# A change to a kernel

A Trainium2 kernel in raw Bass. Each change is traced through the code before it is run; then its result is given, and at the end why.

## The inputs

From the reference program:

~~~python
kernel_name = 'mk_gnn_preln_d4_gnn_r64_4281f3'
~~~

The reference program's inputs, by name, type and shape:

~~~text
x: float32 [100000, 64]
src: int32 [50000]
dst: int32 [50000]
edge_attr_16: float32 [50000, 16]
edge_type_4: int32 [50000]
edge_weight1: float32 [50000, 1]
node_type_2: int32 [100000]
L0_gnn_w1_l: float32 [64, 128]
L0_gnn_w1_r: float32 [64, 128]
L0_gnn_w1_e: float32 [1, 128]
L0_gnn_att1: float32 [8, 16]
L0_gnn_b1: float32 [128]
L0_gnn_w2_l: float32 [128, 128]
L0_gnn_w2_r: float32 [128, 128]
L0_gnn_w2_e: float32 [1, 128]
L0_gnn_att2: float32 [2, 64]
L0_gnn_b2: float32 [64]
L0_gnn_wc: float32 [64, 64]
L0_gnn_bc: float32 [64]
L0_gnn_ln_g: float32 [64]
L0_gnn_ln_b: float32 [64]
L0_gnn_wr: float32 [64, 64]
L0_gnn_br: float32 [64]
L0_gnn_lnr_g: float32 [64]
L0_gnn_lnr_b: float32 [64]
L1_gnn_W: float32 [64, 64]
L1_gnn_a: float32 [1, 128]
L2_gnn_weight: float32 [8, 64, 64]
L2_gnn_w_comp: float32 [16, 8]
L2_gnn_bias: float32 [1, 64]
L3_gnn_W_l: float32 [64, 64]
L3_gnn_b_l: float32 [64]
L3_gnn_W_r: float32 [64, 64]
L3_gnn_b_r: float32 [64]
L3_gnn_W_e: float32 [16, 64]
L3_gnn_att: float32 [4, 16]
L3_gnn_bias: float32 [64]
L3_gnn_gamma: float32 [64]
L3_gnn_beta: float32 [64]
~~~

## The kernel

This version passes the check below. Parts that the changes do not touch are left out, as marked.

~~~python
from contextlib import ExitStack
import concourse.bass as bass
from concourse import mybir
ALU = mybir.AluOpType
ACT = mybir.ActivationFunctionType
F32 = mybir.dt.float32
I32 = mybir.dt.int32
BF16 = mybir.dt.bfloat16
X = mybir.AxisListType.X
P = 128
N, D = 100000, 64
E = 50000
CH = 512
J = CH // P
NCH = -(-E // CH)
EP = NCH * CH
EF = EP // P
U = 2
# ... lines 19 to 21 left out
SKIP = 1 << 20
NTAB = -(-N // P)
EPS = 1e-5
SLOPE = 0.2
SORTED = 1 << (E - 1).bit_length()
SF = SORTED // P
SLAST = E - (P - 1) * EF
HALF = N // 2
# ... lines 30 to 32 left out
XW = D + 2
FAR = 1 << 23
class Chain:
    def __init__(self, eng, sem, per_step):
        self.eng, self.sem, self.per = eng, sem, per_step
    def at(self, it):
        self.base, self.n = it * self.per, 0
    def __call__(self, ins):
        self.n += 1
        ins.then_inc(self.sem, 1)
        self.eng.wait_ge(self.sem, self.base + self.n)
    def done(self):
        assert self.n == self.per, (self.n, self.per)
def steps(eng, body, last=NIT):
# ... lines 47 to 49 left out
def hold(eng, turn, *waits):
    for sem, value in waits:
        eng.wait_ge(sem, value)
        eng.sem_inc(turn, 1)
# ... lines 54 to 65 left out
def line_of_two(dram, n, parts):
    return dram[bass.ds(n * 2 * CH, 2 * CH)].unsqueeze(0).partition_broadcast(parts)
# ... lines 68 to 71 left out
def line(dram, n, parts):
    return dram[bass.ds(n * CH, CH)].unsqueeze(0).partition_broadcast(parts)
# ... lines 74 to 77 left out
    last = (alike or total) // slots * slots
# ... lines 79 to 99 left out
def bcast(ap, n):
    return ap.unsqueeze(2).to_broadcast([ap.shape[0], ap.shape[1], n])
class Mem:
    def __init__(self, nc, ctx, tag):
        self.nc, self.ctx, self.tag = nc, ctx, tag
        self.semaphores = []
        ctx.callback(self.close)
    def close(self):
        if self.semaphores:
            self.nc.clear_and_free_semaphores(self.semaphores)
            self.nc.all_engine_barrier()
    def sb(self, name, shape, dt=F32):
        return self.ctx.enter_context(self.nc.sbuf_tensor(f"{self.tag}_{name}", shape, dt))
    def ps(self, name, shape, dt=F32):
        return self.ctx.enter_context(self.nc.psum_tensor(f"{self.tag}_{name}", shape, dt))
    def sem(self, name):
        self.semaphores.append(self.nc.alloc_semaphore(f"{self.tag}_{name}"))
        return self.semaphores[-1]
    def sems(self, name, n=U):
        return [self.sem(f"{name}{i}") for i in range(n)]
# ... lines 120 to 125 stand in the diff
        ewp = m.sb("ewp", [P, EF])
        etp = m.sb("etp", [P, EF], I32)
        fp = m.sb("fp", [P, EF])
        fc = m.sb("fc", [P, EF])
        fn = m.sb("fn", [P, EF])
        st = m.sb("st", [P, EF])
        keep = m.sb("keep", [P, EF])
        en = m.sb("en", [P, EF])
# ... lines 134 to 140 stand in the diff
        ones = m.sb("ones", [2, CH * 7])
        minus = m.sb("minus", [1, 1])
        beyond = m.sb("beyond", [1, EP - E], I32)
        ewb = [m.sb(f"ewb{i}", [P, EF], BF16) for i in range(3)]
# ... lines 145 to 151 stand in the diff
        counted = m.sb("counted", [P, EF], I32)
        s_ab, s_iota, s_p5, s_pe, s_end = (m.sem(x) for x in "ab iota p5 pe end".split())
        pw = m.ps("pw", [P, P])
        pt = m.ps("pt", [D, D])
        pf = m.ps("pf", [P, 2, P])
        wrow = m.sb("wrow", [1, 2 * P])
        wparts = [m.sb(f"wpart{i}", [1, 2 * P], BF16) for i in range(3)]
        wrest = [m.sb(f"wrest{i}", [1, 2 * P]) for i in range(2)]
        s_ch, s_parts, s_wr = m.sem("ch"), m.sem("parts"), m.sem("wr")
        s_sc = m.sems("sc", 4)
        s_id = m.sem("id")
        key = [m.sb(f"key{i}", [P, SF]) for i in range(2)]
        pay = [m.sb(f"pay{i}", [P, SF]) for i in range(2)]
        tmp = [m.sb(f"tmp{i}", [P, SF // 2]) for i in range(3)]
        sign = m.sb("sign", [P, SF])
        bits = m.sb("bits", [P, SF], I32)
        gray = m.sb("gray", [P, SF], I32)
        place = m.sb("place", [P, SF], I32)
        srcs = m.sb("srcs", [P, SF], I32)
        eid = m.sb("eid", [P, SF], I32)
        bk, bp = m.ps("bk", [P, SF]), m.ps("bp", [P, SF])
        full = E // SF
        s_sort, s_seed, s_cl, s_ld, s_tq, s_tp, s_tr, sorted_, s_so, s_ids = (
            m.sem(x) for x in "sort seed cl ld tq tp tr sorted so ids".split())
        lp = T["XL"].rearrange("n w -> (n w)").unsqueeze(1)
        block = ctx.enter_context(nc.Block())
        merges = range(1, SORTED.bit_length())
        inner = SF.bit_length() - 1
        turns = [k for k in merges if k > inner]
        def current_at_turns():
            cur, out = 0, []
            for k in merges:
                if k > inner:
                    out.append(cur)
                    cur = (cur + k - inner) % 2
                    out.append(cur)
                cur = (cur + min(k, inner)) % 2
            return out
        @block.vector
        def _(dve):
# ... lines 192 to 197 stand in the diff
            nc.vector.memset(beyond[:, :], SKIP)
            nc.vector.memset(ewp[:, :], 0.0)
            nc.vector.memset(etp[:, :], 0)
            nc.vector.memset(eap[:, :], 0.0)
            nc.vector.memset(ones[:, :], 1.0)
            for t, v in ((C["ident"], 0.0), (C["att1b"], 0.0),
# ... lines 204 to 212 stand in the diff
            ch(nc.vector.tensor_copy(fn[:, :], dstn[:, :]))
            nc.vector.tensor_tensor(keep[:, :], fp[:, :], fc[:, :], ALU.is_equal)
# ... lines 215 to 224 stand in the diff
            ch(nc.vector.tensor_tensor(en[:, :], en[:, :], t1[:, :], ALU.mult))
            three_parts(nc, ch, ewp, ewb, rest)
            v = nc.vector
            ch = Chain(dve, s_sort, 0)
            ch.at(0)
            dve.wait_ge(s_seed, 1)
            ch(v.tensor_scalar(gray[:, :], place[:, :], 1, None, ALU.logical_shift_right))
            ch(v.tensor_tensor(gray[:, :], gray[:, :], place[:, :], ALU.bitwise_xor))
            dve.wait_ge(s_ld, 16 * 2)
            dve.wait_ge(pads, 1)
            ch(v.tensor_scalar(pay[0][:, :], srcs[:, :], -float(HALF), None, ALU.add))
            v.tensor_scalar(sign[:, :], pay[0][:, :], 0.0, None, ALU.is_lt)
            ch(v.tensor_scalar(pay[1][:, :], pay[0][:, :], -1.0, float(LEAST - 1), ALU.mult, ALU.add))
            ch(v.scalar_tensor_tensor(bits[:, :], pay[0][:, :], float(LEAST), pay[1][:, :], ALU.add, ALU.max))
            v.tensor_scalar(srcs[:, :], place[:, :], (1 << LOWBITS) - 1, None, ALU.bitwise_and)
            ch(v.tensor_scalar(bits[:, :], bits[:, :], LOWBITS, None, ALU.logical_shift_left))
            v.tensor_scalar(sign[:, :], sign[:, :], -2.0, 1.0, ALU.mult, ALU.add)
            ch(v.tensor_tensor(bits[:, :], bits[:, :], srcs[:, :], ALU.bitwise_or))
            ch(v.tensor_tensor(key[0][:, :], bits[:, :].bitcast(F32), sign[:, :], ALU.mult))
# ... lines 244 to 247 left out
            def exchange_packed(cur, d):
                (ka, kb), (lo, hi) = halves(key[cur], d), halves(key[1 - cur], d)
                v.tensor_tensor(lo, ka, kb, ALU.min)
# ... lines 251 to 264 left out
            def unpack(cur):
                packed = key[cur][:, :].bitcast(I32)
# ... lines 267 to 297 left out
            ch = Chain(dve, s_ch, 1 + PART_OPS)
# ... lines 299 to 302 left out
            for name, heads, again in (("att1", 8, 1), ("att2", 2, 1), ("att3", 4, 2)):
                att = C[name + "b"]
                rows_ = att.shape[0]
                width = P // (heads * again)
                for g in range(again):
                    v.tensor_copy(C[name + "r"][:, :].rearrange("p (g h c) -> p g h c", g=again, c=width)[:, g, :, :],
                                  bcast(att[:, :], width))
            for q in range(2):
                last = v.tensor_copy(ab[:, q, :], C["a1"][:, q:q + 1].to_broadcast([D, P]))
            last.then_inc(s_ab, 1)
            dve.wait_ge(s_iota, 1)
            v.tensor_copy(C["count"][:, :], counted[:, :])
            v.tensor_scalar(p5[:, :], pi[:, :], 5, None, ALU.logical_shift_right).then_inc(s_p5, 1)
            dve.wait_ge(s_p5, 1)
            for q in range(2):
                v.tensor_scalar(C["relp"][:, q:q + 1], p5[:, :], float(4 * q), None, ALU.add)
            dve.wait_ge(s_pe, 1)
            v.tensor_copy(C["wb"][:, :], pw[:, :])
            v.tensor_copy(C["w1t"][0:D, :], pt[:, :])
            v.tensor_copy(C["wft"][:, :, :], pf[:, :, :]).then_inc(s_end, 1)
# ... lines 323 to 344 stand in the diff
        @block.sync
        def _(sp):
            sp.wait_ge(pads, 1)
            def padded(dst, src, before=0):
                lo = EF - before
                if before == 1:
                    sp.dma_start(dst[0:1, 1:EF], src[0:lo].unsqueeze(0)).then_inc(loads, 16)
                    sp.dma_start(dst[1:P - 1, :], src[lo:lo + (P - 2) * EF].rearrange("(p f) -> p f", f=EF)).then_inc(loads, 16)
                    left = E - lo - (P - 2) * EF
                    sp.dma_start(dst[P - 1:P, 0:left], src[E - left:E].unsqueeze(0)).then_inc(loads, 16)
                else:
                    full = (P - 1) * EF
                    s0 = -before
# ... lines 358 to 378 stand in the diff
                              (T["KEEP"], keep), (T["ENDM"], en), (T["ET"], etf)):
                sp.dma_start(full(dram), sbt[:, :]).then_inc(stores, 16)
                n += 16
            for row in range(9):
                sp.dma_start(full(T["EWP"][row]), ewb[row % 3][:, :]).then_inc(stores, 16)
                n += 16
            sp.dma_start(T["EA"][0:16, 0:E], a["edge_attr_t"]).then_inc(stores, 16)
            sp.dma_start(T["EA"][0:16, E:EP], eap[0:16, :]).then_inc(stores, 16)
            n += 32
            sp.dma_start(T["EA"][16:18, :].rearrange("a (b c) -> a b c", c=CH * 7),
                         ones[:, :].unsqueeze(1).to_broadcast([2, NCH // 7, CH * 7])).then_inc(stores, 16)
            n += 16
            sp.dma_start(T["RANK"][E:EP].unsqueeze(0), beyond[:, :]).then_inc(stores, 16)
            sp.dma_start(T["SSRC"][0:1].unsqueeze(0), minus[:, :]).then_inc(stores, 16)
            n += 32
            sp.wait_ge(sorted_, 1)
            sp.dma_start(T["SSRC"][1:1 + SORTED].rearrange("(p f) -> p f", p=P), key[0][:, :]).then_inc(s_so, 16)
            sp.dma_start(T["EID"].rearrange("(p f) -> p f", p=P), eid[:, :]).then_inc(s_so, 16)
            sp.wait_ge(s_so, 32)
            sp.wait_ge(s_ch, 1 + PART_OPS)
            for l, name in enumerate(("we1p", "we2p")):
                for row in range(9):
                    sp.dma_start(C[name][row:row + 1, :], wparts[row // 3][0:1, l * P:(l + 1) * P]).then_inc(s_parts, 16)
            sp.wait_ge(s_parts, 16 * 18)
            sp.wait_ge(s_ids, 64)
            sp.wait_ge(stores, n)
        @block.scalar
        def _(act):
            act.wait_ge(pads, 1)
# ... lines 408 to 414 stand in the diff
                return 1
            loads_ += load(C["wz1"][0:64, :], a["L0_gnn_w1_l"])
            loads_ += load(C["wz1"][64:128, :], a["L0_gnn_w1_r"])
            loads_ += load(C["we1"][:, :], a["L0_gnn_w1_e"])
            loads_ += load(C["wl2"][:, :], a["L0_gnn_w2_l"])
            loads_ += load(C["wr2"][:, :], a["L0_gnn_w2_r"])
            loads_ += load(C["we2"][:, :], a["L0_gnn_w2_e"])
            loads_ += load(C["wz3"][0:64, 0:D], a["L3_gnn_W_l"])
            loads_ += load(C["wz3"][0:64, D:P], a["L3_gnn_W_l"])
            loads_ += load(C["wz3"][64:128, 0:D], a["L3_gnn_W_r"])
            loads_ += load(C["we3"][0:16, 0:D], a["L3_gnn_W_e"])
            loads_ += load(C["we3"][16:17, 0:D], a["L3_gnn_b_l"].unsqueeze(0))
            loads_ += load(C["we3"][17:18, 0:D], a["L3_gnn_b_r"].unsqueeze(0))
            loads_ += load(C["b1"][:, :], a["L0_gnn_b1"].unsqueeze(1))
            loads_ += load(C["b2"][:, :], a["L0_gnn_b2"].unsqueeze(1))
            loads_ += load(C["bl3"][:, :], a["L3_gnn_b_l"].unsqueeze(1))
            loads_ += load(C["b1row"][:, :], a["L0_gnn_b1"].unsqueeze(0))
            for name, of in (("lng", "L0_gnn_ln_g"), ("lnb", "L0_gnn_ln_b"), ("lrg", "L0_gnn_lnr_g"), ("lrb", "L0_gnn_lnr_b"),
                              ("gamma", "L3_gnn_gamma"), ("beta", "L3_gnn_beta"), ("bias3", "L3_gnn_bias")):
                loads_ += load(C[name][:, :], a[of].unsqueeze(0).partition_broadcast(P))
            loads_ += load(C["bias2"][:, :], a["L2_gnn_bias"].partition_broadcast(P))
            for name, w, b in (("wca", "L0_gnn_wc", "L0_gnn_bc"), ("wra", "L0_gnn_wr", "L0_gnn_br")):
                loads_ += load(C[name][0:D, :], a[w])
                loads_ += load(C[name][D:D + 1, :], a[b].unsqueeze(0))
            loads_ += load(C["w1"][:, :], a["L1_gnn_W"])
            for q in range(2):
                loads_ += load(C["a1"][:, q:q + 1], a["L1_gnn_a"][0, q * D:(q + 1) * D].unsqueeze(1))
# ... lines 442 to 448 left out
            for name, of, H, W in (("att1b", "L0_gnn_att1", 8, 16), ("att2b", "L0_gnn_att2", 2, 64), ("att3b", "L3_gnn_att", 4, 16)):
                for h in range(H):
                    loads_ += load(C[name][h * W:(h + 1) * W, h:h + 1], a[of][h].unsqueeze(1))
            for n, cur in enumerate(current_at_turns()):
                act.wait_ge(s_tp, n + 1)
                last = nc.scalar.activation(key[cur][:, :], bk[:, :], ACT.Copy)
                if n // 2 + 1 == len(turns):
                    last = nc.scalar.activation(pay[cur][:, :], bp[:, :], ACT.Copy)
                last.then_inc(s_tr, 1)
            act.wait_ge(wl, 16 * loads_)
            act.sem_inc(s_wr, 1)
        @block.tensor
        def _(pe):
            pe.wait_ge(s_id, 1)
            for n, cur in enumerate(current_at_turns()):
                pe.wait_ge(s_tq, n + 1)
                for tile_, bank in ((key[cur], bk), (pay[cur], bp))[:2 if n // 2 + 1 == len(turns) else 1]:
                    for b in range(SF // P):
                        last = nc.tensor.transpose(bank[:, b * P:(b + 1) * P], tile_[:, b * P:(b + 1) * P], C["ident"][:, :])
                last.then_inc(s_tp, 1)
            pe.wait_ge(s_ab, 1)
            for q in range(2):
                nc.tensor.matmul(pw[:, q * D:(q + 1) * D], ab[:, q, :], C["w1"][:, :], start=True, stop=True)
            nc.tensor.transpose(pt[:, :], C["w1"][:, :], C["ident"][0:D, 0:D])
# ... lines 473 to 478 stand in the diff
PART_OPS = 5
def three_parts(nc, ch, x, parts, rest):
    v = nc.vector
    ch(v.tensor_copy(parts[0][:, :], x[:, :]))
    ch(v.tensor_tensor(rest[0][:, :], x[:, :], parts[0][:, :], ALU.subtract))
    ch(v.tensor_copy(parts[1][:, :], rest[0][:, :]))
    ch(v.tensor_tensor(rest[1][:, :], rest[0][:, :], parts[1][:, :], ALU.subtract))
    ch(v.tensor_copy(parts[2][:, :], rest[1][:, :]))
def positions_block(nc, T):
    with ExitStack() as ctx:
        m = Mem(nc, ctx, "po")
        full = lambda t: t.rearrange("(p f) -> p f", f=EF)
        kind = [m.sb(f"kind{i}", [P, EF], I32) for i in range(2)]
        et, ks, rel = (m.sb(x, [P, EF]) for x in ("et", "ks", "rel"))
        s_ld, s_done, s_st = (m.sem(x) for x in "ld done st".split())
        block = ctx.enter_context(nc.Block())
        @block.sync
        def _(sp):
            for t, name in ((kind[0], "KSRC"), (kind[1], "KDST"), (et, "ET")):
# ... lines 498 to 509 left out
ROOT_SEED = float(0x5F300000 + (1 << 23))
# ... lines 511 to 514 left out
        last = nc.vector.bn_stats(bn[:, g, :], x[:, g, :])
    return last
def norm_factors(nc, ch, bn, sm, ready):
# ... lines 518 to 525 left out
    ch(v.tensor_scalar(b3.bitcast(I32), b1.bitcast(I32), -0.5, ROOT_SEED, ALU.mult, ALU.add))
# ... lines 527 to 533 left out
def gat_block(nc, a, T, C, tag, H, R, wide):
    with ExitStack() as ctx:
# ... lines 536 to 542 left out
        xg = [m.sb(f"xg{k}", [P, J, 2, XW if tag == "a" else W]) for k in slots]
# ... lines 544 to 566 left out
        if tag == "a":
            kind = [m.sb(f"kind{k}", [P, 2, J], I32) for k in slots]
            s_gst = m.sems("gst", SL)
        if tag == "g":
            em = [m.sb(f"em{k}", [P, J]) for k in slots]
            s_em = m.sems("em", SL)
# ... lines 573 to 575 left out
        s_g, s_xb, s_ext, s_ends, s_st, s_xst = (m.sems(x, SL) for x in "g xb ext ends st xst".split())
        s_ps = m.sem("ps")
        names = "gap sq bs bc ln hn hT h z zs zt xl s ed ex den rec sum o div oE turn pturn spturn clear chz ch1 ch3 ch4 tail at"
        S = {n: m.sem(n) for n in names.split()}
        block = ctx.enter_context(nc.Block())
        split = lambda t: t.rearrange("r (p j) -> r p j", j=J)
        table = T[{"a": "XL", "b": "H1", "g": "D3"}[tag]]
        NG = 16 * J * 2
# ... lines 584 to 586 left out
        def _(sp):
            def stored(n, k, q, old):
                if old:
                    hold(sp, S["spturn"], (S["hn"], n - SL + 1))
                sp.dma_start(xb[k][:, :, :, :], rows(T["XSD"], n).rearrange("p j (s d) -> p j s d", s=2)
                             ).then_inc(s_xb[k], 16)
            def extras(n, k, q, old):
                if old:
                    hold(sp, S["spturn"], (S["z"], n - SL + 1))
# ... lines 596 to 599 left out
            def segment_ends(n, k, q, old):
                if old:
                    hold(sp, S["spturn"], (S["ed"], n - SL + 1))
                sp.dma_start(ends[k][:, :], line(T["LAST"], n, P)).then_inc(s_ends[k], 16)
            def masks(n, k, q, old):
                if old:
                    hold(sp, S["spturn"], (S["bs"], n - SL + 1))
                sp.dma_start(em[k][:, :], words(T["ENDM"], n)).then_inc(s_em[k], 16)
            def keep_rows(n, k, q, old):
                hold(sp, S["spturn"], (s_g[k], NG * (q + 1)))
                sp.dma_start(rows(T["XSD"], n).rearrange("p j (s d) -> p j s d", s=2), xg[k][:, :, :, 0:D]
                             ).then_inc(s_xst[k], 16)
            def keep_kinds(n, k, q, old):
                hold(sp, S["spturn"], (S["at"], n + 1))
# ... lines 614 to 619 left out
            elif tag == "b":
# ... lines 621 to 626 left out
        def _(pool):
            def gather(n, k, q, old):
                if old and wide:
                    hold(pool, S["turn"], (S["hT"], n - SL + 1))
                elif old:
                    hold(pool, S["turn"], (S["hn"], n - SL + 1), (s_xst[k], NXST * q))
                    if tag == "a":
                        hold(pool, S["turn"], (S["at"], n - SL + 1))
# ... lines 635 to 642 left out
        def _(dve):
# ... lines 644 to 712 left out
            def quotients(n, k, q, old):
# ... lines 714 to 728 left out
                if tag == "a":
                    to, of = by_head(oE[k][:, :, :].rearrange("p j r -> p (j r)")), by_head(bO[:, :])
                    v.scalar_tensor_tensor(to, of, 0.0, bcast(rec, R // H), ALU.max, ALU.mult
                                           ).then_inc(S["oE"], 1)
                else:
                    of = bO[:, :].rearrange("p (j r) -> p j r", j=J)[:, :, 0:R]
# ... lines 735 to 737 left out
                    v.tensor_tensor(heads_of(oE[k][:, :, 0, :]), heads_of(of),
                                    recT[k][:, :, :].unsqueeze(3).to_broadcast([P, J, H, R // H]), ALU.mult
# ... lines 740 to 752 left out
        def _(act):
            f = nc.scalar.activation
            def normed(n, k, q, old):
# ... lines 756 to 764 left out
                if tag == "a":
                    if old:
                        act.wait_ge(s_gst[k], 32 * q)
                    both = lambda w: xg[k][:, :, :, w].rearrange("p j s -> p s j").bitcast(I32)
# ... lines 769 to 832 left out
        def _(pe):
# ... lines 834 to 837 left out
            def turn(n, k, q, old):
# ... lines 839 to 844 left out
                if wide:
                    for j in range(J):
                        tr(split(bT2[:, :])[:, :, j], xg[k][:, j, 1, :], C["ident"][:, :])
                for j in range(J):
                    src = xg[k][:, j, 0, :] if wide else hn[k][:, j, :, :].rearrange("p s d -> p (s d)")
                    last = tr(split(bT[:, :])[:, :, j], src, C["ident"][:, :])
# ... lines 851 to 866 left out
            def scores(n, k, q, old):
                hold(pe, S["pturn"], (S["zt"], n + 1))
                if later(n):
                    hold(pe, S["pturn"], (S["ed"], n))
                mm(bS[:, :], att[:, :], zt[k][:, :], start=True, stop=True).then_inc(S["s"], 1)
            def results(n, k, q, old):
                hold(pe, S["pturn"], (S["sum"], n + 1))
                if not both:
                    hold(pe, S["pturn"], (S["den"], n + 1))
                if later(n):
                    hold(pe, S["pturn"], (S["oE"], n))
                for j in range(J):
                    last = tr(bO[:, j * P:(j + 1) * P], split(num[k][:, :])[:, :, j], C["ident"][:, :])
                    if not both:
                        last = tr(bD[:, j * P:(j + 1) * P], split(den[k][:, :])[:, :, j], C["ident"][:, :])
                last.then_inc(S["o"], 1)
            def moments(n, k, q, old):
                hold(pe, S["pturn"], (S["sq"], n + 1), (s_em[k], 16 * (q + 1)))
# ... lines 885 to 895 left out
def mlp_block(nc, T, C):
    with ExitStack() as ctx:
# ... lines 898 to 912 left out
        s_hr, s_st = m.sems("hr", SL), m.sems("st", SL)
        s_th, s_h = m.sem("th"), m.sem("h")
        s_mm, s_xn, s_sc, s_g, s_bn = ([m.sem(f"{x}{l}") for l in two] for x in "mm xn sc g bn".split())
        s_t, s_gT, s_d1, s_one, s_pturn, s_f, s_chn = (m.sem(x) for x in "t gT d1 one pturn f chn".split())
        s_chs = [m.sem(f"chs{l}") for l in two]
        block = ctx.enter_context(nc.Block())
        gain = (("lng", "lnb"), ("lrg", "lrb"))
        at = [m.sb(f"at{k}", [P, J], I32) for k in four]
        place = [m.sb(f"place{k}", [P, J], I32) for k in four]
        s_at, s_rank, s_rturn, s_spturn = m.sems("at", SL), m.sems("rank", SL), m.sem("rturn"), m.sem("spturn")
        rank = T["RANK"].unsqueeze(1)
        @block.sync
        def _(sp):
            def load(n, k, q, old):
# ... lines 927 to 929 left out
                if old:
                    hold(sp, s_spturn, (s_rank[k], 16 * J * q))
# ... lines 932 to 935 left out
        def _(pool):
            def ranks(n, k, q, old):
                hold(pool, s_rturn, (s_at[k], 32 * (q + 1)))
# ... lines 939 to 945 left out
        def _(pe):
            pe.wait_ge(s_one, 1)
            def input_turn(n, k, q, old):
                hold(pe, s_pturn, (s_hr[k], 16 * (q + 1)))
                if later(n, 2):
                    hold(pe, s_pturn, (s_h, n - 1))
# ... lines 952 to 962 left out
            def turn(n, k, q, old):
                hold(pe, s_pturn, (s_g[0], n + 1))
                if later(n, 2):
                    hold(pe, s_pturn, (s_gT, n - 1))
# ... lines 967 to 979 left out
        def _(dve):
# ... lines 981 to 995 left out
            def factors(n, k, q, old):
                chn.at(n)
                whole = not isinstance(n, int)
                if later(n):
                    dve.wait_ge(s_xn[0], n if whole else min(n, NCH))
# ... lines 1001 to 1004 left out
            def scale(l):
                gb, bb = (C[x][:, :].unsqueeze(1).to_broadcast([P, J, D]) for x in gain[l])
# ... lines 1007 to 1059 left out
def logit_block(nc, T, C):
    with ExitStack() as ctx:
# ... lines 1062 to 1066 left out
        ix = [m.sb(f"ix{k}", [P, K], I32) for k in slots]
# ... lines 1068 to 1075 left out
        s_ix, s_g, s_ld, s_hs, s_es = (m.sems(x, SL) for x in "ix g ld hs es".split())
        s_xs, s_f, s_hn, s_e, s_ch, s_che, s_turn = (m.sem(x) for x in "xs f hn e ch che turn".split())
        block = ctx.enter_context(nc.Block())
        NG = 16 * K
# ... lines 1080 to 1092 left out
        def _(pool):
            def gather(n, k, q, old):
                hold(pool, s_turn, (s_ix[k], 16 * (q + 1)))
                if old:
                    hold(pool, s_turn, (s_xs, n - SL + 1))
# ... lines 1098 to 1103 left out
        def _(dve):
# ... lines 1105 to 1120 left out
            def logits(n, k, q, old):
# ... lines 1122 to 1125 left out
                for i in range(2):
                    wb = C["wb"][:, i * D:(i + 1) * D].unsqueeze(1).to_broadcast([P, K, D])
# ... lines 1128 to 1156 left out
def pairs_block(nc, T, C, e):
    with ExitStack() as ctx:
        m = Mem(nc, ctx, "pr")
        full = lambda t: t.rearrange("(p f) -> p f", f=EF)
        s, t, own, to, raw = (m.sb(x, [P, EF]) for x in "s t own to raw".split())
# ... lines 1162 to 1167 left out
        s_ld, s_st, s_ch, s_col, s_row, s_carry, s_cin = (m.sem(x) for x in "ld st ch col row carry cin".split())
# ... lines 1169 to 1205 left out
BY_GATHER = 144
BY_PRODUCT = EF - BY_GATHER
def permute_block(nc, T, C, tag, index, inverse, value, out):
    with ExitStack() as ctx:
        m = Mem(nc, ctx, tag)
        SL = 4
        at = m.sb("at", [P, EF], I32)
        atf, near, part, col = (m.sb(x, [P, EF]) for x in "atf near part col".split())
        lhs = [m.sb(f"lhs{k}", [P, P]) for k in range(SL)]
        rhs = [m.sb(f"rhs{k}", [P, BY_PRODUCT]) for k in range(SL)]
        of = m.sb("of", [P, BY_GATHER], I32)
        sums = m.ps("sums", [P, BY_PRODUCT])
        s_at, s_ch, s_hot, s_mm, s_of, s_value, s_clear = (m.sem(x) for x in "at ch hot mm of value clear".split())
        s_g = m.sems("g", 4)
# ... lines 1220 to 1222 left out
        def _(sp):
            sp.dma_start(at[:, :], full(T[index][0:EP])).then_inc(s_at, 16)
            sp.dma_start(of[:, :], full(T[inverse][0:EP])[:, BY_PRODUCT:EF]).then_inc(s_of, 16)
# ... lines 1226 to 1229 left out
        def _(pool):
# ... lines 1231 to 1233 left out
            for b in range(BY_GATHER // 8):
# ... lines 1235 to 1237 left out
                for f in range(8 * b, 8 * b + 8):
                    nc.gpsimd.indirect_dma_start(out[:, BY_PRODUCT + f:BY_PRODUCT + f + 1], None, T["V" + tag].unsqueeze(1),
                                                 bass.IndirectOffsetOnAxis(ap=of[:, f:f + 1], axis=0),
                                                 bounds_check=E - 1, oob_is_err=False).then_inc(s_g[k], 16)
# ... lines 1242 to 1244 left out
        def _(dve):
# ... lines 1246 to 1254 left out
            ch(v.scalar_tensor_tensor(col[:, :], part[:, :], float(-EF), atf[:, :], ALU.mult, ALU.add))
            for c in range(EF):
# ... lines 1257 to 1259 left out
                v.tensor_scalar(lhs[k][:, :], C["count"][:, 0:P], part[:, c:c + 1], None, ALU.is_equal)
                v.tensor_scalar(rhs[k][:, :], C["count"][:, 0:BY_PRODUCT], col[:, c:c + 1], value[:, c:c + 1],
                                ALU.is_equal, ALU.mult).then_inc(s_hot, 1)
# ... lines 1263 to 1270 left out
def softmax_block(nc, T, C, se, al):
    with ExitStack() as ctx:
# ... lines 1273 to 1275 left out
        B = {x: m.sb(x, [P, EF]) for x in names.split()}
# ... lines 1277 to 1283 left out
        s_ld, s_st, s_ch, s_pe, s_up, s_ex, s_exd = (m.sem(x) for x in "ld st ch pe up ex exd".split())
# ... lines 1285 to 1291 left out
        def _(pe):
            for n in range(4):
# ... lines 1294 to 1298 left out
                lo = 0 if n % 2 == 0 else 2
                nc.tensor.transpose(pcol[:, :], carry[:, lo:lo + P], C["ident"][0:1, 0:1]).then_inc(s_pe, 1)
# ... lines 1301 to 1305 left out
        def _(dve):
# ... lines 1307 to 1310 left out
            v.tensor_tensor(B["nfirst"][:, :], B["kp"][:, :], B["kc"][:, :], ALU.is_equal)
            ch(v.tensor_tensor(B["nlast"][:, :], B["kn"][:, :], B["kc"][:, :], ALU.is_equal))
            v.tensor_scalar(B["first"][:, :], B["nfirst"][:, :], -1.0, BIG, ALU.add, ALU.mult)
            ch(v.tensor_scalar(B["last"][:, :], B["nlast"][:, :], -1.0, BIG, ALU.add, ALU.mult))
# ... lines 1315 to 1344 left out
def weigh_edges(nc, T, C):
    with ExitStack() as ctx:
        m = Mem(nc, ctx, "w")
        e, se, sa, al = (m.sb(x, [P, EF]) for x in "e se sa al".split())
        s_st = m.sem("st")
# ... lines 1350 to 1358 left out
def mix_block(nc, T, C):
    with ExitStack() as ctx:
# ... lines 1361 to 1375 left out
        s_ld, s_st = m.sems("ld", SL), m.sems("st", SL)
        s_mg, s_t, s_ag, s_w, s_ng, s_ex, s_o, s_ch, s_clear, s_pturn = (
            m.sem(x) for x in "mg t ag w ng ex o ch clear pturn".split())
        block = ctx.enter_context(nc.Block())
        split = lambda t: t.rearrange("r (p j) -> r p j", j=J)
        @block.sync
        def _(sp):
            def load(n, k, q, old):
                if old:
                    sp.wait_ge(s_o, n - SL + 1)
                for dst, src in ((hs[k][:, :, :], rows(T["HS"], n)), (al[k][:, :], words(T["AL"], n)),
                                 (kp[k][:, :], line(T["KEEP"], n, D)), (dd[k][:, :, :], rows(T["D1"], n))):
                    sp.dma_start(dst, src).then_inc(s_ld[k], 16)
# ... lines 1389 to 1421 left out
        def _(pe):
            def turn(n, k, q, old):
                hold(pe, s_pturn, (s_mg, n + 1))
                if later(n, 2):
                    hold(pe, s_pturn, (s_ag, n - 1))
                for j in range(J):
                    last = nc.tensor.transpose(split(pt[k % 2][:, :])[:, :, j], mg[k][:, j, :], C["ident"][:, :])
                last.then_inc(s_t, 1)
            def project(n, k, q, old):
# ... lines 1431 to 1433 left out
                for j in range(J):
                    last = nc.tensor.matmul(pw[k][:, j, :], split(ag[k][:, :])[:, :, j], C["w1t"][:, :],
# ... lines 1436 to 1454 left out
def relation_block(nc, T, C):
    with ExitStack() as ctx:
# ... lines 1457 to 1482 left out
        s_g, s_xb = (m.sems(x, SL) for x in "g xb".split())
        s_rl, s_kp, s_d2, s_st = (m.sems(x, 2) for x in "rl kp d2 st".split())
        s_xs, s_n, s_f, s_hn, s_t, s_h, s_v, s_sel, s_m, s_ag, s_b, s_o, s_ch, s_cho, s_turn, s_end, s_pturn = (
            m.sem(x) for x in "xs n f hn t h v sel m ag b o ch cho turn end pturn".split())
        block = ctx.enter_context(nc.Block())
        split = lambda t: t.rearrange("r (p j) -> r p j", j=J)
# ... lines 1489 to 1511 left out
        def _(pool):
            def gather(n, k, q, old):
                if old:
                    hold(pool, s_turn, (s_xs, n - SL + 1))
# ... lines 1516 to 1523 left out
        def _(dve):
# ... lines 1525 to 1530 left out
            b2 = C["bias2"][:, :].unsqueeze(1).to_broadcast([P, G, D])
            flat = lambda t: t.rearrange("p u j d -> p (u j) d")
            def norm(n, k, q, old):
# ... lines 1534 to 1545 left out
                of_source = ks[k][:, :, :].rearrange("p u j -> p (u j)").unsqueeze(1).to_broadcast([P, 2, G])
# ... lines 1547 to 1549 left out
            def select(n, k, q, old):
                dve.wait_ge(s_rl[k % 2], 16 * counted(n, k, q))
                for u in two:
                    if later(n, 2):
                        dve.wait_ge(s_m, 2 * (n - 2) + u + 1)
                    for g in two:
                        dve.wait_ge(s_v, 4 * n + 2 * u + g + 1)
                        v.scalar_tensor_tensor(sel[k % 2][u][g][:, :], rl[k % 2][:, u, :], C["relp"][:, g:g + 1], b_v[u][g][:, :],
                                               ALU.is_equal, ALU.mult).then_inc(s_sel, 1)
# ... lines 1559 to 1582 left out
        def _(pe):
            def turn(n, k, q, old):
                hold(pe, s_pturn, (s_hn, n + 1))
                for u in two:
                    if u or later(n):
                        hold(pe, s_pturn, (s_h, 2 * n + u))
                    for j in range(J):
                        last = nc.tensor.transpose(split(b_turn[:, :])[:, :, j],
# ... lines 1591 to 1606 left out
            def turn_back(n, k, q, old):
                hold(pe, s_pturn, (s_ag, 2 * n + 2))
                if later(n):
                    hold(pe, s_pturn, (s_o, n))
                for u in two:
                    for j in range(J):
                        last = nc.tensor.transpose(b_back[:, u, j, :], split(ag[k % 2][:, u, :])[:, :, j],
# ... lines 1614 to 1647 left out
    with ExitStack() as ctx:
        m = Mem(nc, ctx, "fs")
        s_a, s_d = m.sem("a"), m.sem("d")
# ... lines 1651 to 1655 left out
        def _(sp):
# ... lines 1657 to 1659 left out
            sp.dma_start(C["c3"][:, :], T["D3"][SENT].unsqueeze(0).partition_broadcast(P)).then_inc(s_d, 16)
            sp.wait_ge(s_d, 32)
def batch_block(nc, T, C):
    with ExitStack() as ctx:
# ... lines 1664 to 1666 left out
        s_ch, s_pe = m.sem("ch"), m.sem("pe")
# ... lines 1668 to 1672 left out
        def _(dve):
# ... lines 1674 to 1677 left out
            mean, ex2, var, y, t1, t2 = (t[:, i, :] for i in range(6))
            v.tensor_scalar(mean, ps[:, 0:D], 1.0 / N, None, ALU.mult)
            ch(v.tensor_scalar(ex2, ps[:, D:2 * D], 1.0 / N, EPS, ALU.mult, ALU.add))
            ch(v.tensor_tensor(t1, mean, mean, ALU.mult))
            ch(v.tensor_tensor(var, ex2, t1, ALU.subtract))
            ch(v.tensor_scalar(y.bitcast(I32), var.bitcast(I32), -0.5, ROOT_SEED - float(1 << 23), ALU.mult, ALU.add))
            for _ in range(4):
                ch(v.tensor_tensor(t1, y, y, ALU.mult))
                ch(v.scalar_tensor_tensor(t2, t1, -0.5, var, ALU.mult, ALU.mult))
                ch(v.scalar_tensor_tensor(y, t2, 1.5, y, ALU.add, ALU.mult))
            ch(v.tensor_tensor(C["k1"][:, :], y, C["gamma"][:, :], ALU.mult))
            ch(v.tensor_tensor(t1, mean, C["bias3"][:, :], ALU.add))
            ch(v.tensor_tensor(t2, C["bias3"][:, :], t1, ALU.subtract))
            ch(v.tensor_tensor(t1, t2, C["k1"][:, :], ALU.mult))
            ch(v.tensor_tensor(C["k0"][:, :], t1, C["beta"][:, :], ALU.add))
def finish_block(nc, a, T, out, C):
    G = 20
    NR = P * G
    NF = N // NR
    PT = (N - NF * NR) // G
    NT = NF + 1
    SL = 3
    GR = 2
    NG = NCH // GR
    assert (NF * P + PT) * G == N and NCH % GR == 0
# ... lines 1703 to 1706 left out
    with ExitStack() as ctx:
        m = Mem(nc, ctx, "n")
        slots = range(SL)
        x, h = ([m.sb(f"{name}{k}", [P, G, D]) for k in slots] for name in "x h".split())
# ... lines 1711 to 1713 left out
        he, xe = ([m.sb(f"{name}{k}", [P, WIDE * J, D]) for k in slots] for name in "he xe".split())
        ends = m.sb("ends", [NG, J], I32)
        need = m.sb("need", [NG, 1], I32)
        at = C["at"][:, 0, :]
        s_ld, s_st, s_lo = m.sems("ld", SL), m.sems("st", SL), m.sems("lo", SL)
        s_sc = m.sems("sc", 4)
        s_ends, s_need, s_x3, s_f, s_h, s_t, s_gl, s_y, s_ch, s_to, s_cho, s_go, s_yo, s_stored, s_turn = (
            m.sem(q) for q in "ends need x3 f h t gl y ch to cho go yo stored turn".split())
        block = ctx.enter_context(nc.Block())
        parts = lambda n: PT if n == NF else P
        def rows_of(dram, n):
            return dram[n * NR:n * NR + parts(n) * G, :].rearrange("(p g) d -> p g d", g=G)
        def chunks(dram, s):
            lo, hi = of_step(s)
            return dram[lo * CH:hi * CH, :].rearrange("(n p j) d -> p n (j d)", p=P, j=J)
        def of(tile_, s):
            lo, hi = of_step(s)
            return tile_[:, 0:(hi - lo) * J, :]
        def results_of(s):
            lo, hi = of_step(s)
            return yo[:, lo * J:hi * J, :]
        by_chunk_ = lambda t: t.rearrange("p (n j) d -> p n (j d)", j=J)
        bc = lambda w, np_, g: C[w][0:np_, :].unsqueeze(1).to_broadcast([np_, g, D])
        @block.sync
        def _(sp):
            def load(n):
                k = n % SL
                sp.dma_start(x[k][0:parts(n), :, :], rows_of(a["x"], n)).then_inc(s_ld[k], 16)
            def edges(s):
# ... lines 1743 to 1745 left out
                for dst, src in ((results_of(s), T["AG"]), (of(he[k], s), T["HN3"]), (of(xe[k], s), T["X3"])):
                    sp.dma_start(by_chunk_(dst), chunks(src, s)).then_inc(s_lo[k], 16)
            whole = (NG - 1) * GR * CH
            sp.dma_start(ends[0:NG - 1, :], a["dst"][0:whole].rearrange("(g c) -> g c", c=GR * CH)[:, GR * CH - J:GR * CH]
                         ).then_inc(s_ends, 16)
            sp.dma_start(ends[NG - 1:NG, :], a["dst"][E - J:E].unsqueeze(0)).then_inc(s_ends, 16)
# ... lines 1752 to 1755 left out
            for s in range(1, NT + 1):
                n = s - 1
                sp.wait_ge(s_y, n + 1)
                sp.dma_start(rows_of(out, n), h[n % SL][0:parts(n), :, :]).then_inc(s_st[n % SL], 16)
# ... lines 1760 to 1763 left out
        def _(pe):
            for n in range(NT):
                pe.wait_ge(s_st[n % SL], 16 * (n // SL + 1))
                pe.sem_inc(s_stored, 1)
        @block.vector
        def _(dve):
# ... lines 1770 to 1772 left out
            v.tensor_scalar(need[:, :], ends[:, J - 1:J], 1.0 / NR, 1.01, ALU.mult, ALU.add).then_inc(s_need, 1)
            def edge_sums(s):
                lo, hi = of_step(s)
                cho.at(s)
                dve.wait_ge(s_lo[s % SL], 48 * (s // SL + 1))
                r, w = results_of(s), (hi - lo) * J
                cho(v.tensor_tensor(r, r, bc("k1", P, w), ALU.mult))
                cho(v.tensor_tensor(r, r, of(he[s % SL], s), ALU.add))
                v.tensor_tensor(r, r, bc("k0", P, w), ALU.add).then_inc(s_to, 1)
                cho.done()
            def edge_rows(s):
                dve.wait_ge(s_go, s + 1)
                v.tensor_tensor(results_of(s), results_of(s), of(xe[s % SL], s), ALU.add).then_inc(s_yo, 1)
            def batch(n):
                k, np_ = n % SL, parts(n)
                dve.wait_ge(s_h, n + 1)
                v.tensor_tensor(h[k][0:np_, :, :], h[k][0:np_, :, :], bc("k0", np_, G), ALU.add).then_inc(s_t, 1)
            def norm(n):
                k, np_ = n % SL, parts(n)
# ... lines 1792 to 1800 left out
            def result(n):
                k, np_ = n % SL, parts(n)
# ... lines 1803 to 1815 left out
        def _(act):
# ... lines 1817 to 1820 left out
            def gelu(n):
                k, np_ = n % SL, parts(n)
                act.wait_ge(s_t, n + 1)
                f(h[k][0:np_, :, :], h[k][0:np_, :, :], ACT.Gelu).then_inc(s_gl, 1)
            def normed(n):
                k, np_ = n % SL, parts(n)
# ... lines 1827 to 1841 left out
        def _(pool):
            pool.wait_ge(s_ends, 48)
            pool.wait_ge(s_need, 1)
            for g in range(NG):
                tiles = pool.value_load(need[g:g + 1, 0:1], min_val=1, max_val=NT)
                hold(pool, s_turn, (s_stored, tiles))
                for c in range(GR * g, GR * (g + 1)):
                    pool.wait_ge(s_yo, step_of(c) + 1)
                    for j in range(c * J, (c + 1) * J):
                        nc.gpsimd.indirect_dma_start(
                            out, bass.IndirectOffsetOnAxis(ap=C["at"][:, 0, j:j + 1], axis=0), yo[:, j, :], None,
                            bounds_check=N - 1, oob_is_err=False).then_inc(s_sc[c % 4], 16)
# ... lines 1854 to 1856 left out
_INS = ['x', 'nodes', 'src', 'dst', 'edge_attr_t', 'w_comp_t', 'edge_type_4', 'edge_weight1',
# ... lines 1858 to 1862 left out
def program(nc, a, out):
    T = {}
    def table(name, shape, dt=F32):
        T[name] = nc.dram_tensor(f"t_{name}", shape, dt, kind="Internal").ap()
    for name in ("SCAT", "POS", "PSRC", "KSRC", "KDST"):
        table(name, [EP], I32)
    for name in ("LAST", "KEEP", "ENDM", "ET"):
        table(name, [EP])
    table("XL", [N, XW])
# ... lines 1872 to 1875 left out
    table("EID", [SORTED], I32)
    table("RANK", [SORTED], I32)
# ... lines 1878 to 1884 left out
    with ExitStack() as ctx:
# ... lines 1886 to 1898 left out
        C["at"] = m.sb("at", [P, 2, EF], I32)
# ... lines 1900 to 1911 left out
def kernel(**inputs):
# ... lines 1913 to 1920 left out
    ends = _np.full(N, SENT, _np.int32).view(_np.float32)
    inputs["nodes"] = _np.concatenate([_np.asarray(inputs["x"]), kinds[:, None], ends[:, None]], axis=1)
# ... lines 1923 to 1928 left out
    out = nc.dram_tensor("out", (N, D), F32, kind="ExternalOutput").ap()
# ... lines 1930 to 1932 left out
~~~

## The check

Each version is built for the chip and then run in the instruction-level simulator with its race detector on. The run must end, and the outputs must be finite and agree with the reference within bounds. A version can fail by a data race, a semaphore race, a deadlock, NaN or inf, wrong values, a read of memory that it has not written, or a refusal by the build. The simulator fills memory that was never written with NaN and refuses most reads of bytes that still belong to an earlier tile. The race detector takes semaphore waits and drains, with what follows from them, as order. Queue order serves between TensorE's matmuls and transposes, except in the row-tile case below; on another engine it does not order a compute instruction's write after an earlier compute instruction's read, whatever the distance. It also counts as data races, when nothing orders them, two engines on one PSUM bank and 32-partition quadrant, reads included; two matmuls from different row tiles of one tiling mode into one bank and quadrant; and two Pool instructions in which different Q7 cores both read or both write the same 16 partitions, the cores being counted from each operand's start partition. A wait on an engine's compute instruction covers its earlier compute instructions. Most reads of SBUF or PSUM bytes last written under another tensor's name are refused, padding included.

## Change 1, to the kernel above

~~~diff
--- before.py
+++ after.py
@@ -120,6 +120,10 @@
 def prologue_block(nc, a, T, C):
     with ExitStack() as ctx:
         m = Mem(nc, ctx, "su")
+        dstq, nextq = (m.sb(x, [P, EF], I32) for x in ("dstq", "nextq"))
+        fq, gq = (m.sb(x, [P, EF]) for x in ("fq", "gq"))
+        lastq = m.sb("lastq", [QUARTERS - 1, 1], I32)
+        needq = m.sb("needq", [QUARTERS - 1, 1], I32)
         dstp = m.sb("dstp", [P, EF], I32)
         dstc = m.sb("dstc", [P, EF], I32)
         dstn = m.sb("dstn", [P, EF], I32)
@@ -134,7 +138,7 @@
         t1 = m.sb("t1", [P, EF])
         scat = m.sb("scat", [P, EF], I32)
         scatx = m.sb("scatx", [P, EF], I32)
-        t2 = m.sb("t2", [P, EF])
+        posq = m.sb("posq", [P, EF], I32)
         etf = m.sb("etf", [P, EF])
         pos = m.sb("pos", [P, EF], I32)
         eap = m.sb("eap", [18, EP - E])
@@ -145,7 +149,8 @@
         rest = [m.sb(f"rest{i}", [P, EF]) for i in range(2)]
         pads, loads, stores = m.sem("pads"), m.sem("loads"), m.sem("stores")
         cst, dv, pl = m.sem("cst"), m.sem("dv"), m.sem("pl")
-        wl, xlc = m.sem("wl"), m.sem("xlc")
+        wl, quart, s_last, s_need, s_copied, s_turnq = (m.sem(x) for x in "wl quart last need copied turnq".split())
+        xlc = m.sems("xlc", 10)
         ab = m.sb("ab", [D, 2, P])
         pi = m.sb("pi", [P, 1], I32)
         p5 = m.sb("p5", [P, 1], I32)
@@ -192,6 +197,8 @@
             nc.vector.memset(dstp[:, :], N + 1)
             nc.vector.memset(dstc[:, :], N)
             nc.vector.memset(dstn[:, :], N)
+            nc.vector.memset(dstq[:, :], N)
+            nc.vector.memset(nextq[:, :], N)
             nc.vector.memset(C["at"][:, 0, EF - J:EF], 0)
             nc.vector.memset(C["at"][:, 1, EF - J:EF], N - 1)
             nc.vector.memset(srcs[:, :], NONE)
@@ -204,9 +211,20 @@
                          (C["att2b"], 0.0), (C["att3b"], 0.0), (C["cstk"], 0.0), (C["ones_sq"], 1.0), (C["wz3"], 0.0), (C["we3"], 0.0), (C["wca"], 0.0), (C["wra"], 0.0), (C["w1t"], 0.0), (minus, -1.0)):
                 nc.vector.memset(t[:, :], v)
             nc.vector.memset(C["ones_row"][:, :], 1.0).then_inc(pads, 1)
-            dve.wait_ge(loads, 16 * 11)
             ch = Chain(dve, dv, 99)
             ch.at(0)
+            dve.wait_ge(s_last, 16 * (QUARTERS - 1))
+            ch(nc.vector.tensor_scalar(fp[0:QUARTERS - 1, 0:1], lastq[:, :], 10.0 / N, 1.01, ALU.mult, ALU.add))
+            nc.vector.tensor_scalar(needq[:, :], fp[0:QUARTERS - 1, 0:1], 10.0, None, ALU.min).then_inc(s_need, 1)
+            dve.wait_ge(s_need, 1)
+            dve.wait_ge(quart, 16 * 2 * (QUARTERS + 1))
+            nc.vector.tensor_copy(fq[:, :], dstq[:, :])
+            ch(nc.vector.tensor_copy(gq[:, :], nextq[:, :]))
+            ch(nc.vector.tensor_tensor(gq[:, :], gq[:, :], fq[:, :], ALU.is_equal))
+            ch(nc.vector.tensor_scalar(fq[:, :], fq[:, :], float(XW), float(D + 1), ALU.mult, ALU.add))
+            ch(nc.vector.scalar_tensor_tensor(fq[:, :], gq[:, :], float(FAR), fq[:, :], ALU.mult, ALU.add))
+            ch(nc.vector.tensor_copy(scatx[:, :], fq[:, :]))
+            dve.wait_ge(loads, 16 * 11)
             nc.vector.tensor_copy(fp[:, :], dstp[:, :])
             nc.vector.tensor_copy(fc[:, :], dstc[:, :])
             nc.vector.tensor_copy(etf[:, :], etp[:, :])
@@ -215,10 +233,7 @@
             ch(nc.vector.tensor_tensor(en[:, :], fn[:, :], fc[:, :], ALU.is_equal))
             nc.vector.tensor_copy(C["same"][:, :], en[:, :])
             nc.vector.tensor_scalar(st[:, :], en[:, :], -1.0, BIG, ALU.add, ALU.mult)
-            nc.vector.scalar_tensor_tensor(t1[:, :], en[:, :], float(SKIP), fc[:, :], ALU.mult, ALU.add)
-            ch(nc.vector.tensor_scalar(t2[:, :], fc[:, :], float(XW), float(D + 1), ALU.mult, ALU.add))
-            ch(nc.vector.scalar_tensor_tensor(t2[:, :], en[:, :], float(FAR), t2[:, :], ALU.mult, ALU.add))
-            nc.vector.tensor_copy(scatx[:, :], t2[:, :])
+            ch(nc.vector.scalar_tensor_tensor(t1[:, :], en[:, :], float(SKIP), fc[:, :], ALU.mult, ALU.add))
             ch(nc.vector.tensor_copy(scat[:, :], t1[:, :]))
             nc.vector.tensor_scalar(en[:, :], en[:, :], -1.0, 1.0, ALU.mult, ALU.add)
             ch(nc.vector.tensor_scalar(t1[:, :], fc[:, :], float(N) - 0.5, None, ALU.is_lt))
@@ -323,22 +338,28 @@
         @block.gpsimd
         def _(pool):
             nc.gpsimd.iota(pos[:, :], [[1, EF]], base=0, channel_multiplier=EF).then_inc(pl, 1)
+            nc.gpsimd.iota(posq[:, :], [[P * QF, QUARTERS], [1, QF]], base=0, channel_multiplier=QF).then_inc(pl, 1)
             pool.wait_ge(pads, 1)
             nc.gpsimd.affine_select(out=C["ident"][:, :], in_=C["ident"][:, :], compare_op=ALU.not_equal, fill=1.0,
                                     base=0, pattern=[[-1, P]], channel_multiplier=1).then_inc(s_id, 1)
             nc.gpsimd.iota(place[:, :], [[1, SF]], base=0, channel_multiplier=SF).then_inc(s_seed, 1)
             nc.gpsimd.iota(counted[:, :], [[1, EF]], base=0, channel_multiplier=0)
             nc.gpsimd.iota(pi[:, :], [[1, 1]], base=0, channel_multiplier=1).then_inc(s_iota, 1)
-            pool.wait_ge(pl, 1)
-            pool.wait_ge(dv, 5)
-            pool.wait_ge(xlc, 16 * 10)
+            pool.wait_ge(pl, 2)
+            pool.wait_ge(dv, 6)
+            pool.wait_ge(s_need, 1)
             for b in range(EF // 8):
                 k = b % 4
                 if b >= 4:
                     pool.wait_ge(s_sc[k], 16 * 8 * (b // 4))
                 for f in range(8 * b, 8 * b + 8):
+                    if f % QF == 0 and f // QF < QUARTERS - 1:
+                        pieces = pool.value_load(needq[f // QF:f // QF + 1, 0:1], min_val=1, max_val=10)
+                        hold(pool, s_turnq, (s_copied, pieces))
+                    elif f % QF == 0:
+                        pool.wait_ge(s_copied, 10)
                     nc.gpsimd.indirect_dma_start(lp, bass.IndirectOffsetOnAxis(ap=scatx[:, f:f + 1], axis=0),
-                                                 pos[:, f:f + 1].bitcast(F32), None, bounds_check=N * XW - 1,
+                                                 posq[:, f:f + 1].bitcast(F32), None, bounds_check=N * XW - 1,
                                                  oob_is_err=False).then_inc(s_sc[k], 16)
             for k in range(4):
                 pool.wait_ge(s_sc[k], 16 * 8 * chunks_of(k, 4, EF // 8))
@@ -358,21 +379,39 @@
                     sp.dma_start(dst[0:P - 1, :], src[s0:s0 + full].rearrange("(p f) -> p f", f=EF)).then_inc(loads, 16)
                     left = E - s0 - full
                     sp.dma_start(dst[P - 1:P, 0:left], src[s0 + full:E].unsqueeze(0)).then_inc(loads, 16)
+            for q in range(QUARTERS - 1):
+                lo = (q + 1) * P * QF - 1
+                sp.dma_start(lastq[q:q + 1, 0:1], a["dst"][lo:lo + 1].unsqueeze(0)).then_inc(s_last, 16)
+            for shift, tile_ in ((0, dstq), (1, nextq)):
+                for q in range(QUARTERS):
+                    lo = q * P * QF
+                    of = lambda parts: a["dst"][lo + shift:lo + shift + parts * QF].rearrange("(p f) -> p f", f=QF)
+                    if q < QUARTERS - 1:
+                        sp.dma_start(tile_[:, q * QF:(q + 1) * QF], of(P)).then_inc(quart, 16)
+                        continue
+                    whole = (E - shift - lo) // QF
+                    left = E - shift - lo - whole * QF
+                    sp.dma_start(tile_[0:whole, q * QF:(q + 1) * QF], of(whole)).then_inc(quart, 16)
+                    sp.dma_start(tile_[whole:whole + 1, q * QF:q * QF + left], a["dst"][E - left:E].unsqueeze(0)
+                                 ).then_inc(quart, 16)
             padded(dstp, a["dst"], 1)
             padded(dstc, a["dst"])
             padded(dstn, a["dst"], -1)
             padded(ewp, a["edge_weight1"].rearrange("e a -> (e a)"))
             padded(etp, a["edge_type_4"])
             for c in range(0, 10, 2):
-                sp.dma_start(wide_rows(T["XL"], c), wide_rows(a["nodes"], c)).then_inc(xlc, 16)
+                sp.dma_start(wide_rows(T["XL"], c), wide_rows(a["nodes"], c)).then_inc(xlc[c], 16)
             whole = (NCH - 1) * CH
             for i, name in enumerate(("src", "dst")):
                 sp.dma_start(C["at"][:, i, 0:EF - J].rearrange("p (n j) -> p n j", j=J),
                              a[name][0:whole].rearrange("(n p j) -> p n j", p=P, j=J)).then_inc(s_ids, 16)
                 sp.dma_start(C["at"][0:(E - whole) // J, i, EF - J:EF],
                              a[name][whole:E].rearrange("(p j) -> p j", j=J)).then_inc(s_ids, 16)
-            sp.wait_ge(dv, 7 + PART_OPS)
-            sp.wait_ge(pl, 1)
+            for c in range(10):
+                sp.wait_ge(xlc[c], 16)
+                sp.sem_inc(s_copied, 1)
+            sp.wait_ge(dv, 12 + PART_OPS)
+            sp.wait_ge(pl, 2)
             full = lambda t: t.rearrange("(p f) -> p f", f=EF)
             n = 0
             for dram, sbt in ((T["SCAT"], scat), (T["POS"], pos), (T["LAST"], st),
@@ -408,7 +447,7 @@
             act.dma_start(srcs[0:full, :], a["src"][0:full * SF].rearrange("(p f) -> p f", f=SF)).then_inc(s_ld, 16)
             act.dma_start(srcs[full:full + 1, 0:E - full * SF], a["src"][full * SF:E].unsqueeze(0)).then_inc(s_ld, 16)
             for c in range(1, 10, 2):
-                act.dma_start(wide_rows(T["XL"], c), wide_rows(a["nodes"], c)).then_inc(xlc, 16)
+                act.dma_start(wide_rows(T["XL"], c), wide_rows(a["nodes"], c)).then_inc(xlc[c], 16)
             loads_ = 0
             def load(dst, src):
                 act.dma_start(dst, src).then_inc(wl, 16)
@@ -473,6 +512,8 @@
             for q in range(2):
                 last = nc.tensor.transpose(pf[:, q, :], C["wflat"][:, q, :, :].rearrange("p c i -> p (c i)"), C["ident"][:, :])
             last.then_inc(s_pe, 1)
+QUARTERS = 4
+QF = EF // QUARTERS
 def wide_rows(dram, c):
     part = N * XW // 10
     return dram.rearrange("n w -> (n w)")[c * part:(c + 1) * part].rearrange("(r w) -> r w", r=800)
~~~

### Trace

1. Hunks in order.
   - Buffers: adds `dstq`, `nextq`, `fq`, `gq` [P, 392], `lastq`, `needq` [3, 1]; `t2` becomes `posq`.
   - Semaphores: `xlc` becomes ten; adds `quart`, `s_last`, `s_need`, `s_copied`, `s_turnq`.
   - Vector: two memsets, a new section computing `needq` and `scatx`, and the old `t2`/`scatx` lines removed.
   - Pool: second iota; waits become `pl` 2, `dv` 6, `s_need` 1; in the loop, register waits on `s_copied`; the source is `posq`.
   - Sync: loads of `lastq`, `dstq`, `nextq`; a loop turning `xlc[c]` into `s_copied`; waits `dv` 17 and `pl` 2.
   - Scalar: `xlc[c]` on odd copies. Module: `QUARTERS = 4`, `QF`.

2. Constants. `NCH` = 98, `EP` = 50176, `EF` = 392, `QF` = 98, `P * QF` = 12544, and 4 × 12544 = 50176. Both names are module level and are read only when the function runs.

3. Do the quarter loads cover the right edges? For q = 0..2, `of(P)` takes 12544 elements from `lo + shift` into 98 columns. For q = 3, `lo` = 37632.
   - Shift 0: (50000 − 37632) // 98 = 126 and `left` = 20; row 126 starts at edge 49980, which is `E - 20`.
   - Shift 1: 12367 // 98 = 126 and `left` = 19, with source 49981, the successor of 49980.
   - The lambda is called before `lo` changes.
   
   The remaining cells keep the memset value N, written before `pads` rises; sync begins with `sp.wait_ge(pads, 1)`. Every byte read has a writer under its own name.

4. Counts. Each shift issues 3 + 2 = 5 DMAs, ten in all, so `quart` ends at 160 = `16 * 2 * (QUARTERS + 1)`. `s_last` gets 3 × 16 = 48, as waited. Each wait is for the full total, so no partial DMA increments can meet it early.

5. Does `posq` match? Iota pattern `[[P * QF, QUARTERS], [1, QF]]` with multiplier 98 gives 12544q + f + 98p, the edge in `dstq[p, 98q + f]`. The pattern has 4 × 98 = 392 values, the width of the tile. The Trainium skill does not say what the builder asks of a two-level iota pattern over a flat output; element counts agree. The two iotas write different tensors, both from partition 0, so each core keeps its own rows. `pl` reaches 2 from one engine.

6. Index values. `fq` = 66·dst + 65, at most 6599999; with `FAR` it stays below 2^24, so fp32 is exact, within the limit that the Trainium skill gives for VectorE. An edge equal to its successor lands above `N * XW - 1` and is dropped. Padding gives 6600065 before `FAR`, also dropped. Edge 49999 has `nextq` = N, so it differs and is kept. The written values equal the old ones; only the partition and column holding each edge change.

7. Vector ordering. The Trainium skill states that same-engine read-after-write needs a semaphore on VectorE.
   - `ch` 1 writes `fp[0:3, 0:1]` and waits; the `min` reads it and raises `s_need`, which is waited on before `fp` is rewritten.
   - The `fq` copy has no increment of its own, but `ch` 2 on the later `gq` copy covers it.
   - `ch` 3 (`is_equal`), 4 and 5 (`fq`), 6 (`scatx`) each wait.
   
   All operands start at partition 0 in SBUF.

8. Does `dv` still count right? The old chain is `fn` 1, `en` 2, `t2` 3 and 4, `scat` 5, `t1` 6, `en` product 7, then five parts: 12. The new one is 6 + `fn` 7, `en` 8, `t1` 9, `scat` 10, `t1` 11, product 12, parts 17. Sync waits 12 + 5 = 17. Pool waits 6, exactly the `scatx` copy. With the `t2` chains gone, `t1` now carries its own `ch`, so `scat` reads it settled. `en` is rewritten after the `scat` wait, which covers the `st` and `same` reads.

9. Can a scatter hit a row still being copied? `part` = 660000 words = 10000 rows of 66, so row d lies in piece d // 10000. `needq` is d/10000 + 1.01, capped at 10, with d the last target of the quarter, for instance d = 33000: 4.31 gives 4, pieces 0..3. Truncation and rounding both give at least floor(d/10000) + 1; d = 99999 gives 11.01, capped to 10. This needs `dst` ascending, which the finish block also relies on (`ends` holds each group's last targets for `need`). The loop meets f = 0, 98, 196 with register waits and f = 294 with `wait_ge(s_copied, 10)`. Column f belongs to quarter f // 98, so each gate stands before its own columns.

10. Would the race detector treat the scatter as touching all of `XL` while later pieces are in flight? The finish block scatters into `out` after `hold(pool, s_turn, (s_stored, tiles))` with later row stores still pending, the same form of access. So actual addresses are evidently used. Out-of-range indices write nothing.

11. Is `s_copied` sound? Only sync increments it, in order, each time after `sp.wait_ge(xlc[c], 16)`. Each `xlc[c]` receives one DMA, so no shared count lets one copy stand in for another; the shared semaphore would have been unsafe by the Trainium skill's account of two DMAs in flight. A value of k means pieces 0..k−1 have landed.

12. Register load. `needq` is written by vector before `s_need`; pool waits `s_need` 1 ahead of `value_load`, with range 1..10 that the values keep. Partitions 0..2 are used as `need[g:g + 1]` is in the finish block.

13. Deadlock? Sync issues everything after `pads`, then waits the ten `xlc`; scalar issues the odd copies before its later waits. Vector waits only on those DMAs. Pool raises `s_id`, `s_seed` and `s_iota` before blocking on `pl`, `dv` and `s_need`. No cycle. The final gate waits for all ten copies, replacing `16 * 10`.

14. Space and leftovers. Growth is about 6.3 KB per partition, small. About fourteen semaphores are added. `t2` has no printed remaining use in this block; left-out lines cannot be judged.

15. Forecast. No fault was found. The riskiest access is the early scatter into `XL` beside unfinished copies; `hold(pool, s_turnq, (s_copied, pieces))` over the ordered per-piece waits closes it. What remains is builder acceptance of the two-level iota and unseen uses of renamed things. The version is expected to pass.

Verdict before the run: it passes the check (chance of passing: 88 in 100).

### Result

The version passed the check. It also gave the right result on a Trainium2 chip.

## Why change 1 passed

A near version failed with a data race:

~~~text
RaceCondition: Single-core race (core 0)
READ(su_t1) without proper synchronization with prior op WRITE(su_t1) which is DVE instruction #43, but this READ is only synchronized with DVE instructions through #40.
Prior Instruction I-106 : DVE TensorScalarPtr out=[dt.float32@su_t1_set:[[392, 128], [1, 392]]] in=[dt.float32@su_en_set:[[392, 128], [1, 392]], 1048576, dt.float32@su_fc_set:[[392, 128], [1, 392]]] op0=AluOpType.mult reverse0=False op1=AluOpType.add reverse1=False apply_transpose=False is_tensor_scalar_addr=False is_scalar_tensor_tensor=True is_tensor_tensor_scan=False negate_second_output=False 
[cut]
~~~

From that version to this one:

~~~diff
--- before.py
+++ after.py
@@ -234,5 +234,5 @@
             nc.vector.tensor_copy(C["same"][:, :], en[:, :])
             nc.vector.tensor_scalar(st[:, :], en[:, :], -1.0, BIG, ALU.add, ALU.mult)
-            nc.vector.scalar_tensor_tensor(t1[:, :], en[:, :], float(SKIP), fc[:, :], ALU.mult, ALU.add)
+            ch(nc.vector.scalar_tensor_tensor(t1[:, :], en[:, :], float(SKIP), fc[:, :], ALU.mult, ALU.add))
             ch(nc.vector.tensor_copy(scat[:, :], t1[:, :]))
             nc.vector.tensor_scalar(en[:, :], en[:, :], -1.0, 1.0, ALU.mult, ALU.add)
@@ -411,5 +411,5 @@
                 sp.wait_ge(xlc[c], 16)
                 sp.sem_inc(s_copied, 1)
-            sp.wait_ge(dv, 11 + PART_OPS)
+            sp.wait_ge(dv, 12 + PART_OPS)
             sp.wait_ge(pl, 2)
             full = lambda t: t.rearrange("(p f) -> p f", f=EF)
~~~

The easiest place to break was `t1`. Before the change, the `t1` write carried no increment of its own. The two `ch(...)` calls on `t2` stood between it and `ch(nc.vector.tensor_copy(scat[:, :], t1[:, :]))`. A wait on an engine's compute instruction covers its earlier compute instructions, so those calls also settled `t1`.

Change 1 moves that index arithmetic up to `fq` and deletes both calls. What keeps the version right is `ch(nc.vector.scalar_tensor_tensor(t1[:, :], ...))`, whose wait stands directly before the `scat` copy.

The near version had that line without `ch`. Its message names the `t1` write as DVE #43 and says the read is synchronized only through #40. Counting back over the `st` and `same` lines, #40 is the `en` comparison, the last chained instruction. The added `ch` raises the chain from 11 to 12 before `three_parts`, so `dv, 12 + PART_OPS` (17) is the matching total for sync.

The deciding rule is from the Trainium skill: VectorE queue order and its pipeline drain do not make a same-engine read-after-write safe. The message applies the same rule.

The trace in hindsight. The forecast was right. Step 8 decided it: "With the `t2` chains gone, `t1` now carries its own `ch`". Its counts hold on recount: 12 before, 17 after, 6 at the `scatx` copy.

Step 13 is false in "Vector waits only on those DMAs": vector also has `dve.wait_ge(s_seed, 1)` and `dve.wait_ge(s_iota, 1)`. Pool raises both before it blocks on `dv`, so these two waits close no cycle.

Step 10 guessed that the detector goes by actual addresses, and step 5 left the two-level iota open. The pass shows that neither stopped this version. Step 9 assumed ascending `dst`, which no printed line proves. Step 14 left uses of `t2` in left-out lines open; the build's acceptance settles that.

To carry over. When VectorE instructions that carried a semaphore wait are moved or deleted, list every earlier unchained write or read that their wait also covered, give each write a wait or an explicit drain before its bytes are next read or overwritten and each read one before its bytes are overwritten, and recount the totals that other engines wait for.
